# Pacing of the Pool engine's output scatters at the kernel's tail: a scratch memset between the first early stores, and a new interleave of the remaining early stores with the late ones

A Trainium2 kernel in raw Bass, reviewed for correctness before it was run.

## The reference

~~~python
import numpy as np
import jax
import jax.numpy as jnp
def _softmax(x, axis=-1):
    return jax.nn.softmax(x, axis=axis)
def _gelu(x):
    return jax.nn.gelu(x, approximate=True)
def _silu(x):
    return jax.nn.silu(x)
def _sigmoid(x):
    return jax.nn.sigmoid(x)
def _layernorm(x, axis=-1, eps=1e-05):
    m = jnp.mean(x, axis=axis, keepdims=True)
    v = jnp.var(x, axis=axis, keepdims=True)
    return (x - m) / jnp.sqrt(v + eps)
def _scatter_add(tgt, idx, src, axis=0):
    return tgt.at[idx].add(src)
def _segment_sum(src, seg, n):
    return jax.ops.segment_sum(src, seg, n)
kernel_name = 'mk_adaln_d1_jaxref_r8_0cb672'
def setup_inputs(seed: int=0):
    np.random.seed(seed)
    _w = jnp.asarray
    def _L0_attn_setup():
        import jax, jax.numpy as jnp
        import numpy as np
        HEADS = 8
        BLOCK = 32
        key = jax.random.key(seed)
        ks = jax.random.split(key, 4)
        b, n, d, f = (4, 512, 128, 128)
        x = jax.random.normal(ks[0], (b, n, d), dtype=jnp.float32)
        w_qkv = jax.random.normal(ks[1], (3 * d, d), dtype=jnp.float32) * d ** (-0.5)
        w_out = jax.random.normal(ks[2], (d, d), dtype=jnp.float32) * d ** (-0.5)
        b_out = jnp.zeros((d,), dtype=jnp.float32)
        proj = jax.random.normal(ks[3], (HEADS, d // HEADS, f), dtype=jnp.float32) * (d // HEADS) ** (-0.5)
        return {'x': x, 'w_qkv': w_qkv, 'w_out': w_out, 'b_out': b_out, 'proj': proj}
    _L0_attn_in = _L0_attn_setup()
    def _L0_ffn_setup():
        import jax, jax.numpy as jnp
        import numpy as np
        E, D, F, GATE_DIM = (8, 128, 512, 16)
        B, T = (2, 256)
        key = jax.random.key(seed)
        ks = jax.random.split(key, 7)
        s = 0.02
        return {'hidden_states': jax.random.normal(ks[0], (B, T, D), dtype=jnp.float32), 'w_red': jax.random.normal(ks[1], (D, GATE_DIM), dtype=jnp.float32) * s, 'wg': jax.random.normal(ks[2], (E, GATE_DIM), dtype=jnp.float32), 'w1': jax.random.normal(ks[3], (E, D, F), dtype=jnp.float32) * s, 'b1': jax.random.normal(ks[4], (E, F), dtype=jnp.float32) * s, 'w2': jax.random.normal(ks[5], (E, F, D), dtype=jnp.float32) * s, 'b2': jax.random.normal(ks[6], (E, D), dtype=jnp.float32) * s}
    _L0_ffn_in = _L0_ffn_setup()
    _L0_c = _w((lambda *s: np.random.randn(*s).astype(np.float32) * 0.05)(4, 128))
    _L0_wmod = _w((lambda *s: np.random.randn(*s).astype(np.float32) * 0.05)(128, 6 * 128) * 128 ** (-0.5))
    _d = {'L0_attn_x': _L0_attn_in['x'], 'L0_attn_w_qkv': _L0_attn_in['w_qkv'], 'L0_attn_w_out': _L0_attn_in['w_out'], 'L0_attn_b_out': _L0_attn_in['b_out'], 'L0_attn_proj': _L0_attn_in['proj'], 'L0_ffn_w_red': _L0_ffn_in['w_red'], 'L0_ffn_wg': _L0_ffn_in['wg'], 'L0_ffn_w1': _L0_ffn_in['w1'], 'L0_ffn_b1': _L0_ffn_in['b1'], 'L0_ffn_w2': _L0_ffn_in['w2'], 'L0_ffn_b2': _L0_ffn_in['b2'], 'L0_c': _L0_c, 'L0_wmod': _L0_wmod}
    _x0 = _d['L0_attn_x']
    _d['L0_attn_x'] = jax.random.normal(jax.random.fold_in(jax.random.key(seed), 1), (4, 1024, 128), dtype=_x0.dtype)
    del _x0
    return _d
def reference(L0_attn_x, L0_attn_w_qkv, L0_attn_w_out, L0_attn_b_out, L0_attn_proj, L0_ffn_w_red, L0_ffn_wg, L0_ffn_w1, L0_ffn_b1, L0_ffn_w2, L0_ffn_b2, L0_c, L0_wmod):
    def _L0_attn_ref(x, w_qkv, w_out, b_out, proj):
        import jax, jax.numpy as jnp
        import numpy as np
        HEADS = 8
        BLOCK = 32
        b, n, d = x.shape
        h = HEADS
        hd = d // h
        nb = n // BLOCK
        qkv = x @ w_qkv.T
        q, k, v = jnp.split(qkv, 3, axis=-1)
        def to_blocks(t):
            return t.reshape(b, n, h, hd).transpose(0, 2, 1, 3).reshape(b, h, nb, BLOCK, hd)
        q, k, v = (to_blocks(q), to_blocks(k), to_blocks(v))
        qp = jax.nn.elu(jnp.einsum('bhcsd,hdf->bhcsf', q, proj)) + 1.0
        kp = jax.nn.elu(jnp.einsum('bhcsd,hdf->bhcsf', k, proj)) + 1.0
        kv = jnp.einsum('bhcsf,bhcsd->bhcfd', kp, v)
        num = jnp.einsum('bhcsf,bhcfd->bhcsd', qp, kv)
        ksum = kp.sum(axis=3)
        z = 1.0 / (jnp.einsum('bhcsf,bhcf->bhcs', qp, ksum) + 1e-08)
        out = num * z[..., None]
        out = out.reshape(b, h, n, hd).transpose(0, 2, 1, 3).reshape(b, n, d)
        return out @ w_out.T + b_out
    def _L0_ffn_ref(hidden_states, w_red, wg, w1, b1, w2, b2):
        import jax, jax.numpy as jnp
        import numpy as np
        E, D, F, GATE_DIM = (8, 128, 512, 16)
        B, T = (2, 256)
        b, t, c = hidden_states.shape
        x = hidden_states.reshape(-1, c)
        red = x @ w_red
        wg_n = wg / jnp.maximum(jnp.linalg.norm(wg, axis=1, keepdims=True), 0.0001)
        logits = red @ wg_n.T
        gates = jax.nn.softmax(logits, axis=1)
        idx = jnp.argmax(gates, axis=1)
        scores = jnp.take_along_axis(gates, idx[:, None], axis=1)
        h = jax.nn.gelu(jnp.einsum('td,edf->etf', x, w1) + b1[:, None, :], approximate=False)
        y = jnp.einsum('etf,efd->etd', h, w2) + b2[:, None, :]
        out = jnp.take_along_axis(y, idx[None, :, None], axis=0)[0]
        out = out * scores
        return out.reshape(b, t, c)
    x = L0_attn_x
    mod = (_silu(L0_c) @ L0_wmod).reshape(L0_c.shape[0], 6, 1, -1)
    sa, ca, ga, sb, cb, gb = (mod[:, 0], mod[:, 1], mod[:, 2], mod[:, 3], mod[:, 4], mod[:, 5])
    ga = (2 * (ga >= 0) - 1) * jnp.maximum(jnp.abs(ga), 0.25)
    gb = (2 * (gb >= 0) - 1) * jnp.maximum(jnp.abs(gb), 0.25)
    h = _layernorm(x, axis=-1) * (1 + ca) + sa
    x = x + ga * _L0_attn_ref(h, L0_attn_w_qkv, L0_attn_w_out, L0_attn_b_out, L0_attn_proj)
    h = _layernorm(x, axis=-1) * (1 + cb) + sb
    x = x + gb * _L0_ffn_ref(h, L0_ffn_w_red, L0_ffn_wg, L0_ffn_w1, L0_ffn_b1, L0_ffn_w2, L0_ffn_b2)
    return x
_drawn_inputs = setup_inputs
def setup_inputs(seed=0):
    import zlib
    import numpy as np
    out = dict(_drawn_inputs(seed))
    spreads = {'L0_attn_b_out': (0.0, 0.341)}
    factors = {'L0_attn_proj': 8.0,
     'L0_ffn_w_red': 8.0,
     'L0_ffn_wg': 8.0,
     'L0_ffn_w1': 8.0,
     'L0_ffn_b1': 8.0,
     'L0_ffn_w2': 8.0,
     'L0_ffn_b2': 23.641}
    for name, (base, spread) in spreads.items():
        noise = np.random.default_rng([zlib.crc32(name.encode()), seed]).standard_normal(out[name].shape)
        drawn = base * np.exp(spread * noise) if base else spread * noise
        out[name] = jnp.asarray(drawn.astype(out[name].dtype))
    for name, factor in factors.items():
        out[name] = (out[name] * factor).astype(out[name].dtype)
    return out
~~~

## The kernel before

This version passed the check below.

Parts that the change does not touch are left out, as marked.

~~~python
from contextlib import ExitStack
import concourse.bass as bass
from concourse import mybir
P = 128
ALU = mybir.AluOpType
ACT = mybir.ActivationFunctionType
AX = mybir.AxisListType
F32 = mybir.dt.float32
F32R = mybir.dt.float32r
BF16 = mybir.dt.bfloat16
I32 = mybir.dt.int32
EPS = 1e-5
def adaln_kernel(nc, x, w_qkv, w_out, b_out, proj, w_red, wg, w1, b1_t, w2, b2, c_cols, wmod, out):
    B, N, D = x.shape
    H, HD, FEAT = proj.shape
    E, _, F = w1.shape
    GD = w_red.shape[1]
    T = B * N
    NT = T // P
    TG = 4
    GT = TG * P
    NG = T // GT
    GB_ = N // GT
    BLK = 32
    NC = P // BLK
    VW = HD + 1
    HH = H // 2
    FC = F // P
    REGION = T + P
    DUMMY = E * REGION
    SLOTS = NT + E - 1
    RECS = 3
    RING = 6
    EARLY_G = NG - 3
    EARLY = (EARLY_G * GT - E * (P - 1)) // P // RING * RING
    LATE = SLOTS - EARLY
    EARLY_TILES = EARLY_G * TG
    WHOLE = SLOTS // RING * RING
    HEAD = EARLY + RING - 1
    BODY = HEAD + (SLOTS - 1 - HEAD) // RING * RING
    R = 3 * D + 1
    assert D == P and FEAT == P and H * HD == P and HH == NC and 2 * HD == BLK
    assert EARLY == 2 * RING and EARLY * P + E * (P - 1) <= EARLY_G * GT
    xf = x.rearrange("b n d -> (b n) d")
    of = out.rearrange("b n d -> (b n) d")
    sorted_rows = nc.dram_tensor("sorted_rows", [DUMMY + P, R], F32, kind="Internal").ap()
    ctx = ExitStack()
    with ctx:
        def sb(name, shape, dt=F32):
            return ctx.enter_context(nc.sbuf_tensor(name, shape, dt))
        def sem(name):
            return ctx.enter_context(nc.semaphore(name))
        x_all = sb("x_all", [P, NT, D])
        wqkv_sb = sb("wqkv_sb", [P, 3, D])
        proj_bd = sb("proj_bd", [P, H, FEAT])
        mix_hi = sb("mix_hi", [P, 2, H, FEAT], F32R)
        mix_lo = sb("mix_lo", [P, 2, H, FEAT], F32R)
        wvT = sb("wvT", [P, P])
        wo_sb = sb("wo_sb", [P, P])
        wo_perm = sb("wo_perm", [P, P])
        woT = sb("woT", [P, P])
        wo_g = sb("wo_g", [P, B, P])
        bout_bc = sb("bout_bc", [P, D])
        wmod_sb = sb("wmod_sb", [P, 6 * D])
        cT = sb("cT", [P, B])
        ecT = sb("ecT", [P, B])
        siluT = sb("siluT", [P, B])
        silu_bc = sb("silu_bc", [P, B, P])
        modT = sb("modT", [P, 2, NG])
        mod_bc = sb("mod_bc", [P, B, 4, D])
        wred_sb = sb("wred_sb", [P, GD])
        wredT = sb("wredT", [GD, P])
        wg_sb = sb("wg_sb", [E, GD])
        wg_sq = sb("wg_sq", [E, GD])
        wg_n = sb("wg_n", [E, 4])
        wg_u = sb("wg_u", [E, GD])
        wgT = sb("wgT", [GD, E])
        w_gate = sb("w_gate", [P, E])
        w1b2 = sb("w1b2", [P, E * (F + D)])
        w2_sb = sb("w2_sb", [P, E * FC * D])
        b1_cols = sb("b1_cols", [P, E * FC])
        ident = sb("ident", [P, P])
        before = sb("before", [P, P], BF16)
        ones_b = sb("ones_b", [P, P], BF16)
        blk_mask = sb("blk_mask", [P, NC, VW])
        rev = sb("rev", [P, E])
        ids = sb("ids", [P, NT])
        pad_rec = sb("pad_rec", [P, R])
        ln1_st = sb("ln1_st", [P, TG, 6])
        ln1_mv = sb("ln1_mv", [P, TG, 2])
        ln1_ve = sb("ln1_ve", [P, TG])
        ln2_ve = sb("ln2_ve", [P, TG])
        neg_half = sb("neg_half", [P, TG])
        ln1_rs = sb("ln1_rs", [P, TG])
        xc = sb("xc", [P, TG, D])
        xn = sb("xn", [P, TG, D])
        hT = sb("hT", [P, GT])
        hT_hi = sb("hT_hi", [P, 2, GT], F32R)
        hT_lo = sb("hT_lo", [P, 2, GT], F32R)
        vals = sb("vals", [P, TG, H, HD])
        ebuf = sb("ebuf", [P, 2, 2, GT])
        phi = sb("phi", [P, 4, 2, GT])
        a_sb = sb("a_sb", [P, 2, HH, TG, BLK])
        vbd = sb("vbd", [P, TG, H, NC, VW])
        den = sb("den", [P, TG * NC])
        rden = sb("rden", [P, TG * NC])
        o_sb = sb("o_sb", [P, TG * NC, 2, HD])
        oT = sb("oT", [P, TG, P])
        xb = sb("xb", [P, TG, D])
        ln2_st = sb("ln2_st", [P, TG, 6])
        ln2_mv = sb("ln2_mv", [P, TG, 2])
        ln2_rs = sb("ln2_rs", [P, TG])
        h2 = sb("h2", [P, TG, D])
        h2T = sb("h2T", [P, TG, P])
        top = sb("top", [P, TG])
        lgd = sb("lgd", [P, TG, E])
        lge = sb("lge", [P, TG, E])
        lgs = sb("lgs", [P, TG])
        score = sb("score", [P, TG])
        cand = sb("cand", [P, TG, E])
        cmax = sb("cmax", [P, TG])
        pick = sb("pick", [P, TG, E], BF16)
        carry = sb("carry", [P, E])
        posf = sb("posf", [P, TG, E])
        posr3 = sb("posr3", [P, TG, E])
        posr = sb("posr", [P, TG])
        pos = sb("pos", [P, RECS, TG], I32)
        lg_sb = sb("lg_sb", [P, TG, E])
        rec = sb("rec", [P, RECS, TG * R])
        signs = rec[:, 2, 0:2 * B * D].rearrange("p (b j d) -> p b j d", b=B, j=2)
        mags = rec[:, 1, 0:2 * B * D].rearrange("p (b j d) -> p b j d", b=B, j=2)
        def rec_of(g):
            if isinstance(g, int):
                return rec[:, g % RECS, :].rearrange("p (t r) -> p t r", t=TG)
            return rec[:, bass.ds(g % RECS, 1), :].rearrange("p a (t r) -> p (a t) r", t=TG)
        def pos_of(g):
            return pos[:, bass.ds(g % RECS, 1), :].rearrange("p a t -> p (a t)")
        def is_last(g):
            return isinstance(g, int) and g == NG - 1
        def x2_of(g):
            return rec_of(g)[:, :, D:2 * D]
        def h2m_of(g):
            return rec_of(g)[:, :, 0:D]
        cnt = sb("cnt", [P, E])
        full = sb("full", [P, E, NT])
        nt = sb("nt", [P, E])
        endt = sb("endt", [P, E])
        warm = sb("warm", [P, 1])
        tri = sb("tri", [P, E, E])
        upto = sb("upto", [P, E, E])
        enda = sb("enda", [P, E + 1])
        done = sb("done", [P, E + 1])
        hop_a = sb("hop_a", [P, E])
        row_base = sb("row_base", [P, LATE])
        rest = sb("rest", [P, E])
        lden = sb("lden", [P, TG, E])
        skip = sb("skip", [P, 2, E])
        last_row = sb("last_row", [P, E + 1])
        limit = sb("limit", [P, 1])
        row_no = sb("row_no", [P, 1])
        blank = sb("blank", [P, LATE])
        past = sb("past", [P, LATE, E])
        hop = sb("hop", [P, 2, LATE, E])
        expf = sb("expf", [P, LATE])
        rowf = sb("rowf", [P, 2, LATE])
        raw = sb("raw", [P, LATE])
        region0 = sb("region0", [P, E])
        tiles128 = sb("tiles128", [P, NT])
        slot_no = sb("slot_no", [P, SLOTS])
        slot_next = sb("slot_next", [P, LATE])
        exp_i = sb("exp_i", [P, SLOTS], I32)
        row_i = sb("row_i", [P, SLOTS], I32)
        rin = sb("rin", [P, RING, R])
        sT = sb("sT", [P, 2, P])
        spent = x_all[:, 0:(NG - 2) * TG, :].rearrange("p t d -> p (t d)")
        w_slot = [spent[:, b * (F + D):(b + 1) * (F + D)] for b in range(4)]
        w_slot.append(proj_bd[:, :, :].rearrange("p h f -> p (h f)")[:, 0:F + D])
        w_slot.append(wmod_sb[:, 0:F + D])
        yo_early = vbd[:, :, :, :, :].rearrange("p t h c w -> p (t h c w)")[:, 0:EARLY * D].rearrange("p (s d) -> p s d", d=D)
        gT = sb("gT", [P, 2, FC, P])
        y1 = sb("y1", [P, 2, D])
        y2 = sb("y2", [P, 2, D])
        yo = sb("yo", [P, RING, D])
        tok = sb("tok", [P, RING], I32)
        tok_early = sb("tok_early", [P, EARLY], I32)
        ps = ctx.enter_context(nc.psum_tensor("ps", [P, 8, 512], F32))
        x_ps = [ps[:, 2 * i:2 * i + 2, :] for i in range(2)]
        a_ps = ps[:, 4, 0:GT // NC]
        t_ps = ps[:, 5, :]
        o_ps = ps[:, 6, 0:TG * NC * VW]
        h_ps = [ps[:, 2 * i:2 * i + 2, :] for i in range(2)]
        def s_bank(s_early, b):
            return ps[:, 5 if s_early or b % 2 == 0 else 7, 0:P]
        def y_bank(s_early, b):
            return ps[:, 4 if s_early or b % 2 == 0 else 6, 0:D]
        m_ps = ps[:, 7, :]
        o_ps_last = ps[:, 7, 0:TG * NC * VW]
        l_attn = sem("l_attn"); l_mod = sem("l_mod"); l_c = sem("l_c"); l_gate = sem("l_gate"); l_x0 = sem("l_x0"); l_x = sem("l_x")
        l_exp = sem("l_exp")
        c_pool = sem("c_pool"); c_tri = sem("c_tri"); c_dve = sem("c_dve"); c_mix = sem("c_mix"); c_exp = sem("c_exp"); set_silu = sem("set_silu")
        p_mix = sem("p_mix"); p_cols = sem("p_cols"); p_wv = sem("p_wv"); p_rows = sem("p_rows"); p_turn = sem("p_turn"); p_gate = sem("p_gate")
        set_khi = sem("set_khi"); set_mix = sem("set_mix"); set_cols = sem("set_cols"); set_wv = sem("set_wv"); set_rows = sem("set_rows")
        set_mod = sem("set_mod"); c_mod = sem("c_mod"); set_turn = sem("set_turn"); set_gate = sem("set_gate"); set_wg = sem("set_wg")
        set_perm = sem("set_perm"); c_wg = sem("c_wg"); c_wgr = sem("c_wgr"); set_wog = sem("set_wog"); set_bout = sem("set_bout")
        s_x = sem("s_x"); s_a = sem("s_a"); s_av = sem("s_av"); s_y = sem("s_y"); s_xt = sem("s_xt")
        s_v = sem("s_v"); s_h2t = sem("s_h2t"); s_lg = sem("s_lg"); s_rk = sem("s_rk")
        s_exp = sem("s_exp"); s_asb = sem("s_asb"); s_ht = sem("s_ht"); s_h2ts = sem("s_h2ts"); s_ex = sem("s_ex")
        s_neg = sem("s_neg"); s_xb = sem("s_xb"); s_gbs = sem("s_gbs"); s_scat = [sem(f"s_scat{i}") for i in range(RECS)]
        s_phi = sem("s_phi"); s_ln1 = sem("s_ln1"); s_xn = sem("s_xn"); s_vbd = sem("s_vbd"); s_nrm = sem("s_nrm")
        s_on = sem("s_on"); s_ot = sem("s_ot"); s_x2 = sem("s_x2"); s_ln2 = sem("s_ln2"); s_h2 = sem("s_h2")
        s_rt = sem("s_rt"); s_pick = sem("s_pick"); s_sc = sem("s_sc"); s_lgd = sem("s_lgd"); s_ps = sem("s_ps"); s_pos = sem("s_pos")
        s_hi = sem("s_hi"); s_lo = sem("s_lo"); s_vs = sem("s_vs"); s_nh = sem("s_nh"); s_lgs = sem("s_lgs"); s_ids = sem("s_ids"); s_xc = sem("s_xc"); s_nm = sem("s_nm"); s_gs = sem("s_gs"); s_pr = sem("s_pr"); f_s = sem("f_s"); seq_pool = sem("seq_pool"); seq_dve = sem("seq_dve"); s_rs1 = sem("s_rs1"); s_rs2 = sem("s_rs2"); s_tab = sem("s_tab"); s_cr = sem("s_cr"); s_table = sem("s_table"); s_ta = sem("s_ta"); s_tail = sem("s_tail"); s_last = sem("s_last"); s_blank = sem("s_blank")
        f_in = [sem(f"f_in{b}") for b in range(RING)]
        f_t = sem("f_t"); f_table = sem("f_table"); f_ts = sem("f_ts"); f_w = sem("f_w"); f_wa = sem("f_wa"); f_m = sem("f_m"); f_oa = sem("f_oa"); s_early = sem("s_early"); s_th = sem("s_th"); f_h = sem("f_h"); f_g = sem("f_g")
        f_y = sem("f_y"); f_yd = sem("f_yd");
        f_out = [sem(f"f_out{b}") for b in range(RING)]
        block = ctx.enter_context(nc.Block())
        @block.sync
        def _(sp):
            sp.dma_start(wqkv_sb[:, :, :], w_qkv.rearrange("(j r) d -> r j d", j=3)).then_inc(l_attn, 16)
            sp.dma_start(proj_bd[:, 0, :], proj.rearrange("h k f -> (h k) f")).then_inc(l_attn, 16)
            xt = xf.rearrange("(t p) d -> p t d", p=P)
            sp.dma_start(x_all[:, 0:TG, :], xt[:, 0:TG, :]).then_inc(l_x0, 16)
            sp.dma_start(cT[:, :], c_cols).then_inc(l_c, 16)
            sp.dma_start(wmod_sb[:, :], wmod).then_inc(l_mod, 16)
            sp.dma_start(wo_sb[:, :], w_out).then_inc(l_gate, 16)
            sp.dma_start(bout_bc[:, :], b_out.rearrange("(a d) -> a d", a=1).partition_broadcast(P)).then_inc(l_gate, 16)
            sp.dma_start(wred_sb[:, :], w_red).then_inc(l_gate, 16)
            sp.dma_start(wg_sb[:, :], wg).then_inc(l_gate, 16)
            sp.dma_start(x_all[:, TG:NT, :], xt[:, TG:NT, :]).then_inc(l_x, 16)
            by_expert = w1b2[:, :].rearrange("p (e f) -> p e f", e=E)
            sp.dma_start(by_expert[:, :, 0:F], w1.rearrange("e d f -> d e f")).then_inc(l_exp, 16)
            sp.dma_start(w2_sb[:, :].rearrange("p (e c d) -> p e c d", e=E, c=FC),
                         w2.rearrange("e (c p) d -> p e c d", p=P)).then_inc(l_exp, 16)
            sp.dma_start(b1_cols[:, :], b1_t).then_inc(l_exp, 16)
            sp.dma_start(by_expert[:, :, F:F + D], b2.rearrange("(a e) f -> a e f", a=1).partition_broadcast(P)).then_inc(l_exp, 16)
            sp.wait_ge(c_dve, 1)
            for e in range(E + 1):
                sp.dma_start(sorted_rows[e * REGION:e * REGION + P, :], pad_rec[:, :]).then_inc(s_tail, 16)
            def fetch(s, row):
                sp.dma_start(rin[:, s % RING, :], sorted_rows[bass.ds(row, P), :]).then_inc(f_in[s % RING], 16)
            def row_of(s):
                return sp.value_load(row_i[0:1, s:s + 1], min_val=0, max_val=DUMMY)
            def load_slot(s, b):
                row = sp.value_load(row_i[0:1, bass.ds(s, 1)], min_val=0, max_val=DUMMY)
                sp.dma_start(rin[:, b, :], sorted_rows[bass.ds(row, P), :]).then_inc(f_in[b], 16)
            def reload_slot(s, b):
                sp.wait_ge(f_yd, s - RING + 1)
                load_slot(s, b)
# ... lines 250 to 271 left out
        def _(pool):
            g_ = nc.gpsimd
            g_.memset(ident[:, :], 0.0).then_inc(c_pool, 1)
            g_.memset(ones_b[:, :], 1.0).then_inc(c_pool, 1)
            g_.memset(blk_mask[:, :, :], 1.0).then_inc(c_pool, 1)
            g_.memset(neg_half[:, :], -0.5)
            g_.memset(tri[:, :, :], 1.0).then_inc(c_tri, 1)
            g_.memset(enda[:, 0:1], 0.0)
            g_.memset(done[:, E:E + 1], 0.0)
            pool.wait_ge(c_tri, 1)
            g_.affine_select(out=tri[:, :, :], in_=tri[:, :, :], compare_op=ALU.is_ge, fill=0.0,
                             base=0, pattern=[[1, E], [-1, E]], channel_multiplier=0)
            g_.iota(tiles128[:, :], [[P, NT]], base=0, channel_multiplier=0, allow_small_or_imprecise_dtypes=True)
            g_.iota(region0[:, :], [[REGION, E]], base=P, channel_multiplier=0, allow_small_or_imprecise_dtypes=True)
            g_.iota(slot_no[:, :], [[1, SLOTS]], base=0, channel_multiplier=0, allow_small_or_imprecise_dtypes=True)
            g_.iota(slot_next[:, :], [[1, LATE]], base=1, channel_multiplier=0, allow_small_or_imprecise_dtypes=True)
            g_.iota(row_no[:, :], [[0, 1]], base=0, channel_multiplier=1, allow_small_or_imprecise_dtypes=True)
            g_.memset(last_row[:, E:E + 1], float(DUMMY))
            g_.iota(rev[:, :], [[-1, E]], base=E, channel_multiplier=0, allow_small_or_imprecise_dtypes=True)
            g_.iota(ids[:, :], [[P, NT]], base=0, channel_multiplier=1,
                    allow_small_or_imprecise_dtypes=True).then_inc(c_pool, 1)
            pool.wait_ge(c_pool, 4)
            g_.affine_select(out=ident[:, :], in_=ident[:, :], compare_op=ALU.not_equal, fill=1.0,
                             base=0, pattern=[[-1, P]], channel_multiplier=1).then_inc(c_pool, 1)
            g_.affine_select(out=before[:, :], in_=ones_b[:, :], compare_op=ALU.is_gt, fill=0.0,
                             base=0, pattern=[[1, P]], channel_multiplier=-1).then_inc(c_pool, 1)
            g_.affine_select(out=blk_mask[:, :, :], in_=blk_mask[:, :, :], compare_op=ALU.is_ge, fill=0.0,
                             base=0, pattern=[[-BLK, NC], [0, VW]], channel_multiplier=1).then_inc(c_pool, 1)
            pool.wait_ge(c_pool, 7)
            g_.affine_select(out=blk_mask[:, :, :], in_=blk_mask[:, :, :], compare_op=ALU.is_ge, fill=0.0,
                             base=BLK - 1, pattern=[[BLK, NC], [0, VW]], channel_multiplier=-1).then_inc(c_pool, 1)
            pool.wait_ge(l_attn, 32)
            g_.affine_select(out=proj_bd[:, 1:H, :], in_=proj_bd[:, 0:1, :].broadcast_to([P, H - 1, FEAT]),
                             compare_op=ALU.is_ge, fill=0.0, base=-HD,
                             pattern=[[-HD, H - 1], [0, FEAT]], channel_multiplier=1).then_inc(c_pool, 1)
            pool.wait_ge(c_pool, 9)
            g_.affine_select(out=proj_bd[:, :, :], in_=proj_bd[:, :, :], compare_op=ALU.is_ge, fill=0.0,
                             base=HD - 1, pattern=[[HD, H], [0, FEAT]], channel_multiplier=-1).then_inc(c_pool, 1)
            def rsqrt(out, in_, done):
                n = in_.shape[0]
                g_.tensor_tensor(out, in_, neg_half[0:n, 0:in_.shape[1]], ALU.pow).then_inc(done, 1)
            def norm1_apply(g):
                pool.wait_ge(l_x, 16)
                pool.wait_ge(s_ln1, 3 * g + 3)
                rsqrt(ln1_rs[:, :], ln1_ve[:, :], s_rs1)
                g_.tensor_tensor(xc[:, :, :], x_all[:, bass.ds(g * TG, TG), :], ln1_mv[:, :, 0:1].broadcast_to([P, TG, D]),
                                 ALU.subtract).then_inc(s_xc, 1)
                pool.wait_ge(s_rs1, g + 1)
                pool.wait_ge(s_xc, g)
                pool.wait_ge(s_xt, g)
                g_.tensor_tensor(xn[:, :, :], xc[:, :, :], ln1_rs[:, :].unsqueeze(2).broadcast_to([P, TG, D]),
                                 ALU.mult).then_inc(s_xn, 1)
            pool.wait_ge(s_ln1, 3)
            rsqrt(ln1_rs[:, :], ln1_ve[:, :], s_rs1)
            def setup_rows():
                pool.wait_ge(set_mod, 1)
                pool.wait_ge(set_turn, 1)
                g_.tensor_tensor(wo_g[:, :, :], woT[:, :].unsqueeze(1).broadcast_to([P, B, P]), mod_bc[:, :, 0, :],
                                 ALU.mult).then_inc(set_wog, 1)
                pool.wait_ge(set_wog, 1)
                pool.wait_ge(l_gate, 64)
                g_.tensor_tensor(mod_bc[:, :, 0, :], mod_bc[:, :, 0, :],
                                 bout_bc[:, :].unsqueeze(1).broadcast_to([P, B, D]), ALU.mult).then_inc(set_bout, 1)
            def wait_then(s, value):
                pool.wait_ge(s, value)
                pool.sem_inc(seq_pool, 1)
            def residual_base(g, first):
                pool.wait_ge(l_x, 16)
                pool.wait_ge(l_x0, 16)
                pool.wait_ge(set_bout, 1)
                if not first:
                    pool.wait_ge(s_x2, g)
                g_.tensor_tensor(xb[:, :, :], x_all[:, bass.ds(g * TG, TG), :],
                                 mod_bc[:, bass.ds(g // GB_, 1), 0, :].broadcast_to([P, TG, D]), ALU.add).then_inc(s_xb, 1)
            def split_lo(g):
                pool.wait_ge(s_hi, g + 1)
                g_.tensor_tensor(hT_lo[:, bass.ds(g % 2, 1), :].rearrange("p a n -> p (a n)"), hT[:, :],
                                 hT_hi[:, bass.ds(g % 2, 1), :].rearrange("p a n -> p (a n)").bitcast(F32), ALU.subtract).then_inc(s_lo, 1)
            def norm2_scale(g, first):
                pool.wait_ge(s_rs2, g + 1)
                pool.wait_ge(s_nh, g + 1)
                g_.tensor_tensor(h2[:, :, :], h2[:, :, :], ln2_rs[:, :].unsqueeze(2).broadcast_to([P, TG, D]), ALU.mult).then_inc(s_nm, 1)
                pool.wait_ge(s_nm, g + 1)
                if not first:
                    pool.wait_ge(s_h2t, g)
                g_.tensor_tensor(h2m_of(g), h2[:, :, :], mod_bc[:, bass.ds(g // GB_, 1), 1, :].broadcast_to([P, TG, D]),
                                 ALU.add).then_inc(s_h2, 1)
            def build_scale(g, first):
                pool.wait_ge(s_sc, g + 1)
                to = rec_of(g)
                g_.tensor_copy(to[:, :, 3 * D:3 * D + 1], ids[:, bass.ds(g * TG, TG)].unsqueeze(2)).then_inc(s_ids, 1)
                g_.tensor_tensor(to[:, :, 2 * D:3 * D], mod_bc[:, bass.ds(g // GB_, 1), 3, :].broadcast_to([P, TG, D]),
                                 score[:, :].unsqueeze(2).broadcast_to([P, TG, D]), ALU.mult).then_inc(s_gbs, 1)
            def scatter(g, tiles=range(TG)):
                if 0 in tiles:
                    pool.wait_ge(s_pos, g + 1)
                    pool.wait_ge(s_gbs, g + 1)
                    pool.wait_ge(s_ids, g + 1)
                    pool.wait_ge(s_h2, g + 1)
                for t in tiles:
                    g_.indirect_dma_start(out=sorted_rows[:, :],
                                          out_offset=bass.IndirectOffsetOnAxis(ap=pos[:, g % RECS, t:t + 1], axis=0),
                                          in_=rec[:, g % RECS, t * R:(t + 1) * R], in_offset=None).then_inc(s_scat[g % RECS], 16)
            def step(g, nxt=False, prev=False, prev2=False, prev3=False, firstp=False, firstp2=False):
                if prev2:
                    norm2_scale(g - 2, firstp2)
                if prev3:
                    scatter(g - 3, [0])
                if prev:
                    residual_base(g - 1, firstp)
                if prev3:
                    scatter(g - 3, [1])
                if nxt:
                    norm1_apply(g + 1)
                if prev3:
                    scatter(g - 3, [2])
                if isinstance(g, int) and g == 0:
                    pool.wait_ge(c_wg, 3)
                    rsqrt(wg_n[:, 2:3], wg_n[:, 1:2], c_wgr)
                if nxt:
                    split_lo(g + 1)
                if prev3:
                    scatter(g - 3, [3])
                if isinstance(g, int) and g == 0:
                    setup_rows()
                if prev2:
                    build_scale(g - 2, firstp2)
                if prev:
                    pool.wait_ge(s_ln2, 3 * g)
                    rsqrt(ln2_rs[:, :], ln2_ve[:, :], s_rs2)
            split_lo(0)
            step(0, nxt=True)
            step(1, nxt=True, prev=True, firstp=True)
            step(2, nxt=True, prev=True, prev2=True, firstp2=True)
            for g in range(3, NG - 1):
                step(g, nxt=True, prev=True, prev2=True, prev3=True)
            step(NG - 1, prev=True, prev2=True, prev3=True)
            def put_early(s):
                wait_then(f_yd, s + 1)
                g_.indirect_dma_start(out=of[:, :], out_offset=bass.IndirectOffsetOnAxis(ap=tok_early[:, s:s + 1], axis=0),
                                      in_=yo_early[:, s, :], in_offset=None, bounds_check=T - 1,
                                      oob_is_err=False).then_inc(f_oa, 16)
            def put(s, b):
                wait_then(f_yd, s + 1)
                g_.indirect_dma_start(out=of[:, :], out_offset=bass.IndirectOffsetOnAxis(ap=tok[:, b:b + 1], axis=0),
                                      in_=yo[:, b, :], in_offset=None, bounds_check=T - 1,
                                      oob_is_err=False).then_inc(f_out[b], 16)
            residual_base(NG - 1, False)
            scatter(NG - 3, [0, 1])
            norm2_scale(NG - 2, False)
            pool.wait_ge(s_ln2, 3 * NG)
            rsqrt(ln2_rs[:, :], ln2_ve[:, :], s_rs2)
            scatter(NG - 3, [2, 3])
            build_scale(NG - 2, False)
            scatter(NG - 2)
            build_scale(NG - 1, False)
            scatter(NG - 1)
            for s in range(RING):
                put_early(s)
            for s in range(EARLY, SLOTS):
                put(s, s % RING)
                if (s - EARLY) % 3 == 2 and (s - EARLY) // 3 < EARLY - RING:
                    put_early(RING + (s - EARLY) // 3)
            pool.wait_ge(f_oa, 16 * EARLY)
            for b in range(RING):
                pool.wait_ge(f_out[b], 16 * ((LATE - b + RING - 1) // RING))
        @block.scalar
        def _(act):
            act.wait_ge(l_c, 16)
            nc.scalar.activation(ecT[:, :], cT[:, :], ACT.Exp, scale=-1.0).then_inc(c_exp, 1)
            def keep_mix_k(i):
                act.wait_ge(p_mix, 2 * i + 2)
                nc.scalar.copy(mix_hi[:, 1, 4 * i:4 * i + 4, :].rearrange("p h f -> p (h f)"), ps[:, 2 * i + 1, :]).then_inc(set_khi, 1)
            def exp_head(g, h, between):
                act.wait_ge(s_x, 2 * (H * g + h + 1))
                if not (isinstance(g, int) and g == 0 and h < 2):
                    act.wait_ge(s_phi, 2 * (H * g + h - 1))
                nc.scalar.activation(ebuf[:, h % 2, :, :], x_ps[h % 2], ACT.Relu, scale=-1.0).then_inc(s_neg, 1)
                between()
                act.wait_ge(s_neg, H * g + h + 1)
                for j in range(2):
                    nc.scalar.activation(ebuf[:, h % 2, j, :], ebuf[:, h % 2, j, :], ACT.Exp, scale=-1.0).then_inc(s_exp, 1)
            def keep_a(g, h, first):
                act.wait_ge(s_a, H * g + h + 1)
                if h % HH == 0 and not first:
                    act.wait_ge(s_av, 2 * g + h // HH - 1)
                nc.scalar.copy(a_sb[:, h // HH, h % HH, :, :], a_ps.rearrange("p (t s) -> p t s", t=TG)).then_inc(s_asb, 1)
            def keep_hT(g, first):
                act.wait_ge(s_xt, g + 1)
                if first:
                    act.wait_ge(set_cols, 1)
                else:
                    act.wait_ge(s_v, g)
                    act.wait_ge(s_lo, g)
                nc.scalar.activation(hT[:, :], t_ps, ACT.Identity, bias=modT[:, 0, bass.ds(g, 1)],
                                     scale=modT[:, 1, bass.ds(g, 1)]).then_inc(s_ht, 1)
            def keep_v(g, first):
                act.wait_ge(s_v, g + 1)
                if not first:
                    act.wait_ge(s_vbd, g)
                nc.scalar.copy(vals[:, :, :, :].rearrange("p t h d -> p (t h d)"), t_ps).then_inc(s_vs, 1)
            def keep_h2T(g):
                act.wait_ge(s_h2t, g + 1)
                nc.scalar.copy(h2T[:, :, :].rearrange("p t d -> p (t d)"), ps[:, 6, :] if is_last(g) else m_ps).then_inc(s_h2ts, 1)
            def keep_logits(g):
                act.wait_ge(s_lg, g + 1)
                if not (isinstance(g, int) and g == 0):
                    act.wait_ge(s_lgd, g)
                nc.scalar.copy(lg_sb[:, :, :].rearrange("p t e -> p (t e)"), (ps[:, 6, :] if is_last(g) else m_ps)[:, 0:TG * E]).then_inc(s_lgs, 1)
            def gate_exp(g):
                act.wait_ge(s_lgd, g + 1)
                if isinstance(g, int) and g >= NG - 2:
                    nc.scalar.activation(lge[:, :, :], lgd[:, :, :], ACT.Tanh, scale=0.5).then_inc(s_ex, 1)
                else:
                    nc.scalar.activation(lge[:, :, :], lgd[:, :, :], ACT.Exp).then_inc(s_ex, 1)
            def keep_in(s, b):
                act.wait_ge(f_t, s + 1)
                nc.scalar.copy(sT[:, b % 2, :], s_bank(isinstance(s, int) and s < EARLY, b)).then_inc(f_ts, 1)
            def gelu(s, b):
                e = act.value_load(exp_i[0:1, bass.ds(s, 1)], min_val=0, max_val=E - 1)
                for j in range(FC // 2):
                    act.wait_ge(f_h, 2 * s + j + 1)
                    for i in range(2):
                        c_ = 2 * j + i
                        last = nc.scalar.activation(gT[:, b, c_, :], h_ps[b][:, j, i * P:(i + 1) * P], ACT.Gelu,
                                                    bias=b1_cols[:, bass.ds(e * FC + c_, 1)])
                last.then_inc(f_g, 1)
            def take_early(s):
                e = act.value_load(exp_i[0:1, s:s + 1], min_val=0, max_val=E - 1)
                if s >= RING:
                    act.wait_ge(f_s, s - RING + 1)
                nc.scalar.copy(w_slot[s % RING], w1b2[:, bass.ds(e * (F + D), F + D)]).then_inc(f_wa, 1)
            def step(g, now, prev, prev2, nxt, first=False, first2=False):
                for h in range(H):
                    def older():
                        if h < 2 and prev:
                            keep_a(g - 1, h + 6, first2)
                        if h >= 2 and now:
                            keep_a(g, h - 2, first)
                    if h == 3 and prev2:
                        keep_h2T(g - 2)
                    if h == 4 and prev2:
                        keep_logits(g - 2)
                    if now:
                        exp_head(g, h, older)
                    else:
                        older()
                    if h == 0 and now:
                        keep_v(g, first)
                    if h == 5 and prev2:
                        gate_exp(g - 2)
                    if h == 5 and nxt:
                        keep_hT(g + 1, False)
                    if h == 5 and is_last(g):
                        act.wait_ge(s_early, 2)
                        act.wait_ge(l_exp, 64)
                        act.wait_ge(s_xb, NG - 1)
                        act.wait_ge(set_rows, B)
                        take_early(0)
            keep_mix_k(0)
            keep_hT(0, True)
            keep_mix_k(1)
            step(0, True, False, False, True, first=True)
            step(1, True, True, False, True, first2=True)
            with act.Fori(2, NG - 1) as g:
                step(g, True, True, True, True)
            step(NG - 1, True, True, True, False)
            keep_a(NG - 1, H - 2, False)
            keep_in(0, 0)
            take_early(1)
            nc.scalar.activation(warm[:, :], neg_half[:, 0:1], ACT.Gelu).then_inc(f_table, 1)
            keep_in(1, 1)
            keep_a(NG - 1, H - 1, False)
            gelu(0, 0)
            take_early(2)
            keep_in(2, 2)
            gelu(1, 1)
            take_early(3)
            keep_in(3, 3)
            keep_h2T(NG - 2)
            gelu(2, 0)
            take_early(4)
            keep_logits(NG - 2)
            keep_in(4, 4)
            gate_exp(NG - 2)
            gelu(3, 1)
            take_early(5)
            keep_h2T(NG - 1)
            keep_in(5, 5)
            keep_logits(NG - 1)
            gelu(4, 0)
            take_early(6)
            gate_exp(NG - 1)
            keep_in(6, 6)
            gelu(5, 1)
            for s in range(RING + 1, EARLY):
                take_early(s)
                keep_in(s, s)
                gelu(s - 1, (s - 1) % 2)
            gelu(EARLY - 1, (EARLY - 1) % 2)
            act.wait_ge(s_table, 2)
            keep_in(EARLY, EARLY)
            with act.Fori(EARLY, WHOLE - RING + 1, RING) as s:
                for b in range(RING):
                    keep_in(s + b + 1, b + 1)
                    gelu(s + b, b % 2)
            for s in range(WHOLE, SLOTS):
                if s + 1 < SLOTS:
                    keep_in(s + 1, s + 1)
                gelu(s, s % 2)
        @block.tensor
        def _(pe):
            mm = nc.tensor.matmul
            def keep_busy(n, bank):
                for _ in range(n):
                    mm(bank, ones_b[:, :], ones_b[:, :].unsqueeze(1).broadcast_to([P, 4, P]), start=True, stop=True)
            pe.wait_ge(c_pool, 2)
            keep_busy(11, m_ps)
# ... lines 590 to 1325 left out
_INS = ["L0_attn_x", "L0_attn_w_qkv", "L0_attn_w_out", "L0_attn_b_out", "L0_attn_proj", "L0_ffn_w_red", "L0_ffn_wg",
        "L0_ffn_w1", "L0_ffn_b1", "L0_ffn_w2", "L0_ffn_b2", "L0_c", "L0_wmod"]
def kernel(**inputs):
# ... lines 1329 to 1333 left out
    for name in _INS:
# ... lines 1335 to 1340 left out
        args.append(nc.dram_tensor(f"in_{name}", a.shape, mybir.dt.from_np(a.dtype), kind="ExternalInput").ap())
    shape = inputs["L0_attn_x"].shape
    out = nc.dram_tensor("out_0", shape, F32, kind="ExternalOutput").ap()
# ... lines 1344 to 1347 left out
~~~

## The change

The change spaces out the writes of finished early slots to the output, so that they do not crowd the DMA queues while the late slots are being fetched. Before each of the first six `put_early` calls the Pool engine clears a scratch tile `gap`, which acts as a short delay. The other six early stores are now issued one after every fourth late slot instead of every third, which spreads them over more of the tail.

~~~diff
--- before.py
+++ after.py
@@ -90,8 +90,9 @@
         ln1_mv = sb("ln1_mv", [P, TG, 2])
         ln1_ve = sb("ln1_ve", [P, TG])
         ln2_ve = sb("ln2_ve", [P, TG])
         neg_half = sb("neg_half", [P, TG])
+        gap = sb("gap", [P, TG, D])
         ln1_rs = sb("ln1_rs", [P, TG])
         xc = sb("xc", [P, TG, D])
         xn = sb("xn", [P, TG, D])
         hT = sb("hT", [P, GT])
@@ -426,13 +427,14 @@
             scatter(NG - 2)
             build_scale(NG - 1, False)
             scatter(NG - 1)
             for s in range(RING):
+                g_.memset(gap[:, :, :], 0.0)
                 put_early(s)
             for s in range(EARLY, SLOTS):
                 put(s, s % RING)
-                if (s - EARLY) % 3 == 2 and (s - EARLY) // 3 < EARLY - RING:
-                    put_early(RING + (s - EARLY) // 3)
+                if s % 4 == 3 and s // 4 - 3 < EARLY - RING:
+                    put_early(s // 4 - 3 + RING)
             pool.wait_ge(f_oa, 16 * EARLY)
             for b in range(RING):
                 pool.wait_ge(f_out[b], 16 * ((LATE - b + RING - 1) // RING))
         @block.scalar
~~~

## The check

The check is the build for the chip, then a run in the instruction-level simulator with its race detector on. The run must end, and the outputs must be finite and agree with the reference within bounds. The ways it can end:

A. it passes
B. a data race: two accesses to the same memory (SBUF, PSUM or DRAM) that nothing orders, a PSUM bank conflict among them
C. a semaphore race: a wait that different increments can meet, or an increment or clear that is not ordered with a wait and can change what the wait sees
D. deadlock or hang: instructions wait on each other for ever, whether the build finds the cycle, the simulator stops, or the run times out
E. NaN or inf turns up in an output or on the way
F. wrong values: finite, but they differ from the reference by more than the check allows
G. a read of memory that was never written or still holds another tile's data, or an access out of bounds
H. the build refuses the kernel: no space, an operand or instruction that the hardware rules do not allow, or a check of the builder such as low-precision accumulation
I. the chip stops the program with an error

## The review, before the run

**Constants.** T=4096, NT=32, NG=8, E=8, SLOTS=39, RING=6, EARLY=12, LATE=27.

**Counts of `f_oa`.** The first loop issues `put_early(0..5)`. In the second loop `s` runs 12..38. The test `s % 4 == 3 and s // 4 - 3 < 6` holds at s=15, 19, 23, 27, 31 and 35. There `s // 4 - 3` is 0, 1, 2, 3, 4 and 5, so `put_early(s // 4 - 3 + RING)` covers 6..11, each once. The next candidate, 39, is outside the range. That makes twelve stores, or 192 increments, which matches `pool.wait_ge(f_oa, 16 * EARLY)`. No early slot is lost or written twice.

**Counts of `f_out`.** The `put(s, s % RING)` calls are unchanged, so the last waits still match.

**Order of early data against its store.** `put_early(k)` still starts with `wait_then(f_yd, k + 1)`. For k=6..11 Pool has already passed `wait_then(f_yd, s + 1)` with s≥15, so the wait is already met. Each early slot has its own place in `yo_early` and its own column of `tok_early`. A later store therefore does not meet a reuse within the early set. `yo_early` lies over `vbd` (1536 of 2176 words), and attention has finished with that buffer by the tail.

**Deadlock.** Stores of late slots release the `yo` ring through `f_out[b]`. Their order among themselves is unchanged. The added memsets wait for nothing. Early stores moved behind `put(15)`, `put(19)` and so on need only `f_yd` values already reached. In the code shown, `f_oa` is waited on only by Pool at the end, so delaying its increments holds up no one.

**DRAM output.** Slots hold disjoint tokens. Padding rows are handled by `bounds_check=T - 1, oob_is_err=False`. Stores already overlapped one another without waits in the passing version, so a permutation adds no conflict.

**SBUF space.** `gap` takes 4·128·4 = 2048 bytes per partition. The listed tensors come to about 206,740 bytes before, hence about 208,800 after, plus some hundreds of bytes of rounding. The Trainium skill's SBUF page gives about 208 KiB (212,992 bytes) usable once the descriptor scratch is taken off. It fits with roughly 3 KiB to spare.

**Operand rules.** `g_.memset(gap[:, :, :], 0.0)` is a contiguous fp32 write to SBUF from Pool. It touches no PSUM and has a legal shape. `gap` is never read, so it cannot bring in unwritten data or change a value.

**Least trusted place.** Six memsets write the same `gap` from one engine, with no `then_inc` and no wait on completion between them. `pool.sem_inc(seq_pool, 1)` runs on the sequencer and proves nothing about a memset's end. A detector that demanded a semaphore for every same-engine conflict would call this a write-after-write race.

The kernel waits for its own Pool results on reads, for example `pool.wait_ge(s_nm, g + 1)`. It also waits on `set_wog` before overwriting `mod_bc[:, :, 0, :]`, which Pool had just read.

Against a race: no instruction reads `gap`. All six memsets have the same pattern, so each Q7 core rewrites its own 16 partitions in its own order. The skill's GPSIMD page warns about a later instruction reading what another core wrote, which is not the case here. The passing code already relies on in-order completion on Pool: the unsignalled `neg_half` memset is covered by the `c_tri` increment of the next one. On the PE, `keep_busy` overwrites one bank eleven times with no wait. An in-order rewrite of a dead tile should therefore be accepted.

**End of program.** The last memset has no semaphore, but several later Pool instructions and the end of the block follow it.

**Numerics.** Unchanged.

Chances: A 0.64, B 0.26, C 0.02, D 0.02, E 0.005, F 0.015, G 0.01, H 0.02, I 0.01.

Forecast: A

## The result

The version failed with a data race.

~~~text
RaceCondition: Single-core race (core 0)
WRITE(gap) without proper synchronization with prior op WRITE(gap) which is Pool instruction #139, but this WRITE is only synchronized with Pool instructions through #134.
Prior Instruction I-896 :  PL Memset out=[dt.float32@gap_set:[[512, 128], [1, 512]]] mode=Const constant=0 
Current Instruction I-902 :  PL Memset out=[dt.float32@gap_set:[[512, 128], [1, 512]]] mode=Const constant=0 
~~~

## The repair

A later version passed the same check. Against the failing version:

~~~diff
--- before.py
+++ after.py
@@ -85,19 +85,18 @@
         blk_mask = sb("blk_mask", [P, NC, VW])
         rev = sb("rev", [P, E])
         ids = sb("ids", [P, NT])
         pad_rec = sb("pad_rec", [P, R])
         ln1_st = sb("ln1_st", [P, TG, 6])
         ln1_mv = sb("ln1_mv", [P, TG, 2])
         ln1_ve = sb("ln1_ve", [P, TG])
         ln2_ve = sb("ln2_ve", [P, TG])
         neg_half = sb("neg_half", [P, TG])
-        gap = sb("gap", [P, TG, D])
         ln1_rs = sb("ln1_rs", [P, TG])
         xc = sb("xc", [P, TG, D])
         xn = sb("xn", [P, TG, D])
         hT = sb("hT", [P, GT])
         hT_hi = sb("hT_hi", [P, 2, GT], F32R)
         hT_lo = sb("hT_lo", [P, 2, GT], F32R)
         vals = sb("vals", [P, TG, H, HD])
         ebuf = sb("ebuf", [P, 2, 2, GT])
         phi = sb("phi", [P, 4, 2, GT])
@@ -401,20 +400,20 @@
                     pool.wait_ge(s_ln2, 3 * g)
                     rsqrt(ln2_rs[:, :], ln2_ve[:, :], s_rs2)
             split_lo(0)
             step(0, nxt=True)
             step(1, nxt=True, prev=True, firstp=True)
             step(2, nxt=True, prev=True, prev2=True, firstp2=True)
             for g in range(3, NG - 1):
                 step(g, nxt=True, prev=True, prev2=True, prev3=True)
             step(NG - 1, prev=True, prev2=True, prev3=True)
-            def put_early(s):
-                wait_then(f_yd, s + 1)
+            def put_early(s, behind=0):
+                wait_then(f_yd, s + 1 + behind)
                 g_.indirect_dma_start(out=of[:, :], out_offset=bass.IndirectOffsetOnAxis(ap=tok_early[:, s:s + 1], axis=0),
                                       in_=yo_early[:, s, :], in_offset=None, bounds_check=T - 1,
                                       oob_is_err=False).then_inc(f_oa, 16)
             def put(s, b):
                 wait_then(f_yd, s + 1)
                 g_.indirect_dma_start(out=of[:, :], out_offset=bass.IndirectOffsetOnAxis(ap=tok[:, b:b + 1], axis=0),
                                       in_=yo[:, b, :], in_offset=None, bounds_check=T - 1,
                                       oob_is_err=False).then_inc(f_out[b], 16)
             residual_base(NG - 1, False)
@@ -422,20 +421,19 @@
             norm2_scale(NG - 2, False)
             pool.wait_ge(s_ln2, 3 * NG)
             rsqrt(ln2_rs[:, :], ln2_ve[:, :], s_rs2)
             scatter(NG - 3, [2, 3])
             build_scale(NG - 2, False)
             scatter(NG - 2)
             build_scale(NG - 1, False)
             scatter(NG - 1)
             for s in range(RING):
-                g_.memset(gap[:, :, :], 0.0)
-                put_early(s)
+                put_early(s, RING)
             for s in range(EARLY, SLOTS):
                 put(s, s % RING)
                 if s % 4 == 3 and s // 4 - 3 < EARLY - RING:
                     put_early(s // 4 - 3 + RING)
             pool.wait_ge(f_oa, 16 * EARLY)
             for b in range(RING):
                 pool.wait_ge(f_out[b], 16 * ((LATE - b + RING - 1) // RING))
         @block.scalar
         def _(act):
~~~

## Which parts matter

Each of these was run through the same check:

- only the part of the repair at lines 410 to 411 (from `def put_early(s):`) of the failing version: failed with a data race, as before
- the repair without its part at lines 94 to 94 (from `gap = sb("gap", [P, TG, D])`) of the failing version: passed the check

## Why

The fault is one line, `g_.memset(gap[:, :, :], 0.0)`, inside `for s in range(RING):`. It runs six times, and every trip writes the whole of the same tile. It has no `.then_inc`, and nothing that Pool waits on between two trips says that one of these writes has finished.

In code order, a trip on Pool is the memset, then `pool.wait_ge(s, value)` on `f_yd`, then `pool.sem_inc(seq_pool, 1)`, then the indirect DMA with `.then_inc(f_oa, 16)`. The next trip starts with the next memset. Three things lie between two memsets, and none waits for the first write:

- The `f_yd` wait concerns a finished slot. Its increments are in lines left out, but the message shows that it carries Pool's knowledge of itself no further than #134.
- `seq_pool` is raised by `pool.sem_inc`, which is not attached to the memset, and Pool does not wait on it here.
- `f_oa` counts the stores' DMA, and Pool waits on it only after both loops.

So the second write is issued with the earlier one still unproven. The tool says so: the earlier write is "Pool instruction #139", and the later one "is only synchronized with Pool instructions through #134".

The gap of five fits the code. `scatter(NG - 1)` waits for `s_gbs`, which the product in `build_scale(NG - 1, False)` raises. Then come four indirect DMAs, then the first memset. If each DMA takes one number, that product is #134, the DMAs are #135 to #138 and the first memset is #139. This numbering is an inference. The message does not name the trips, though the second memset is the earliest that can conflict.

The repair deletes the memset, and with it both accesses that the message names. This is a cure and no mere silencing, because the tile carried no data and only took up time.

The repair replaces the delay with a real condition. `put_early(s, RING)` holds early store `s` until `f_yd` reaches `s + 1 + behind`, which is `s + 7`.

The runs of parts separate these lines:

- The new signature and wait of `put_early` alone, with the memsets kept and `behind` at its default of 0, failed with a data race, as before. That part does not remove it.
- The repair without deleting `gap = sb("gap", [P, TG, D])` passed. The declaration is harmless.

What remains is the part that drops the memset and passes `RING`. These two were not run apart. Since the race is between two memsets of `gap`, dropping them is sufficient reason. Whether `put_early(s, RING)` with the memsets kept would still race is not run.

The new interleave, `if s % 4 == 3 and s // 4 - 3 < EARLY - RING:`, is in both the failing and the passing version, so it had no part in the failure.

Keeping the memset with an increment, and a wait on it before the next one, would be another way out; not run.

## On a chip

Probably only the checker objects: nothing in the change reads `gap`, and every write puts the same zeros in the same bytes. The Trainium skill's GPSIMD page says that each core serves its own 16 partitions and starts an instruction after finishing its share of the one before, so equal patterns are rewritten core by core in order. No chip run is shown.

## The review in hindsight

The review found the exact place, gave the missing `then_inc` and wait as the reason, put 0.26 on B, and then chose A. The step that went wrong is "An in-order rewrite of a dead tile should therefore be accepted." It took the checker to go by whether harm is possible, when it asks whether a wait or an explicit drain orders the two accesses.

Both precedents were weak. For the `neg_half` memset, the next memset raises `c_tri` and Pool does run `pool.wait_ge(c_tri, 1)`: that is a completed wait covering an earlier instruction. In the `gap` loop no later Pool compute instruction raises anything that Pool then waits on. `keep_busy` is on the PE, and its passing says nothing about Pool.

Better precedents were printed on Pool itself. `blk_mask` is rewritten after `pool.wait_ge(c_pool, 4)` and again after `pool.wait_ge(c_pool, 7)`, `proj_bd` after `pool.wait_ge(c_pool, 9)`, and `mod_bc[:, :, 0, :]` after `pool.wait_ge(set_wog, 1)`, the last of which the review named itself. These rewrites also read the tile, so they are not bare write-after-write cases. Asking which wait proves that the earlier write of `gap` has finished would have found none in the code shown.

The counts of the stores, the space and the deadlock reasoning were borne out: the interleave stayed in the passing version, and the repair with `gap` still declared passed too.

## What to carry to other kernels

When a change puts an instruction without a semaphore into a loop, check its output against its own previous trip: the race detector reported two Pool memsets of one tile although both write the same constant. Program order on Pool did not count as ordering, and neither did the wait on `f_yd` between the two writes, since it did not show the first write finished; a wait on another engine can order two writes where its increment itself follows the completion of the first. To delay a stream of DMAs, wait on a semaphore that already tracks the progress wanted, as the passing version does, in place of dummy work on a scratch tile, and check that this progress does not itself need the delayed DMAs. A pattern that passes on one engine does not show that it passes on another.
